# A change to a kernel

A Trainium2 kernel in Tile for eight cores. Each change is traced through the code before it is run; then its result is given, and at the end why.

## The inputs

From the reference program:

~~~python
kernel_name = 'mk_prb_d1_jaxref_r2_07ff84'
_drawn_inputs = setup_float32
def setup_float32(seed: int=0):
    np.random.seed(seed)
    _w = jnp.asarray
    def _L0_attn_setup():
        import jax, jax.numpy as jnp
        import numpy as np
        N_HEAD = 16
        Q_DIM = 64
        V_DIM = 64
        WINDOW = 129
        DIL = 1
        key = jax.random.key(0)
        ks = jax.random.split(key, 9)
        B, N, E = (1, 1024, 512)
        s = 0.02
        return {'x': jax.random.normal(ks[0], (B, N, E), jnp.float32), 'Wq': jax.random.normal(ks[1], (E, N_HEAD * Q_DIM), jnp.float32) * s, 'bq': jax.random.normal(ks[2], (N_HEAD * Q_DIM,), jnp.float32) * s, 'Wk': jax.random.normal(ks[3], (E, N_HEAD * Q_DIM), jnp.float32) * s, 'bk': jax.random.normal(ks[4], (N_HEAD * Q_DIM,), jnp.float32) * s, 'Wv': jax.random.normal(ks[5], (E, N_HEAD * V_DIM), jnp.float32) * s, 'bv': jax.random.normal(ks[6], (N_HEAD * V_DIM,), jnp.float32) * s, 'Wo': jax.random.normal(ks[7], (N_HEAD * V_DIM, E), jnp.float32) * s, 'bo': jax.random.normal(ks[8], (E,), jnp.float32) * s}
    _L0_attn_in = _L0_attn_setup()
    def _L0_ffn_setup():
        import jax, jax.numpy as jnp
        import numpy as np
        D_MODEL = 512
        M = 64
        INNER = 16
        key = jax.random.key(0)
        ks = jax.random.split(key, 9)
        def init(k, shape, fan_in):
            bound = 1.0 / np.sqrt(fan_in)
            return jax.random.uniform(k, shape, jnp.float32, -bound, bound)
        x = jax.random.normal(ks[0], (16, 2048, D_MODEL), dtype=jnp.float32)
        Win = init(ks[1], (D_MODEL, M), D_MODEL)
        bin_ = init(ks[2], (M,), D_MODEL)
        W1 = init(ks[3], (M, INNER), 1)
        b1 = init(ks[4], (M, INNER), 1)
        W2 = init(ks[5], (M, INNER), INNER)
        b2 = init(ks[6], (M,), INNER)
        Wout = init(ks[7], (M, D_MODEL), M)
        bout = init(ks[8], (D_MODEL,), M)
        return {'x': x, 'Win': Win, 'bin_': bin_, 'W1': W1, 'b1': b1, 'W2': W2, 'b2': b2, 'Wout': Wout, 'bout': bout}
    _L0_ffn_in = _L0_ffn_setup()
    _d = {'L0_attn_x': _L0_attn_in['x'], 'L0_attn_Wq': _L0_attn_in['Wq'], 'L0_attn_bq': _L0_attn_in['bq'], 'L0_attn_Wk': _L0_attn_in['Wk'], 'L0_attn_bk': _L0_attn_in['bk'], 'L0_attn_Wv': _L0_attn_in['Wv'], 'L0_attn_bv': _L0_attn_in['bv'], 'L0_attn_Wo': _L0_attn_in['Wo'], 'L0_attn_bo': _L0_attn_in['bo'], 'L0_ffn_Win': _L0_ffn_in['Win'], 'L0_ffn_bin_': _L0_ffn_in['bin_'], 'L0_ffn_W1': _L0_ffn_in['W1'], 'L0_ffn_b1': _L0_ffn_in['b1'], 'L0_ffn_W2': _L0_ffn_in['W2'], 'L0_ffn_b2': _L0_ffn_in['b2'], 'L0_ffn_Wout': _L0_ffn_in['Wout'], 'L0_ffn_bout': _L0_ffn_in['bout']}
    _x0 = _d['L0_attn_x']
    _d['L0_attn_x'] = jax.random.normal(jax.random.fold_in(jax.random.key(0), 1), (8, 1024, 512), dtype=_x0.dtype)
    del _x0
    return _d
def setup_float32(seed=0):
    import zlib
    import numpy as np
    out = dict(_drawn_inputs(seed))
    spreads = {}
    factors = {'L0_attn_bq': 25.596,
     'L0_attn_bk': 41.617,
     'L0_attn_bv': 4.228,
     'L0_attn_bo': 3.025,
     'L0_ffn_bin_': 8.0}
    for name, (base, spread) in spreads.items():
        noise = np.random.default_rng([zlib.crc32(name.encode()), seed]).standard_normal(out[name].shape)
        drawn = base * np.exp(spread * noise) if base else spread * noise
        out[name] = jnp.asarray(drawn.astype(out[name].dtype))
    for name, factor in factors.items():
        out[name] = (out[name] * factor).astype(out[name].dtype)
    return out
def setup_inputs():
    return {k: jnp.asarray(v).astype(jnp.bfloat16) for k, v in setup_float32(0).items()}
~~~

## The kernel

This version passes the check below.

~~~python
import concourse.bass as bass
import concourse.tile as tile
from concourse import mybir
from concourse.libnrt import PhysicalAddress, get_dma_mask_from_physical, logical_to_physical_core_id
from concourse.masks import make_identity
BF = mybir.dt.bfloat16
F32 = mybir.dt.float32
AF = mybir.ActivationFunctionType
ALU = mybir.AluOpType
AX = mybir.AxisListType
ENG = mybir.EngineType
def input_shard_spec():
    return {"L0_attn_x": (("core_a", "core_b", "hbm"), None, None)}
def root_of(arm):
    rank = arm.logical % 8
    return rank, logical_to_physical_core_id(arm.logical - rank, arm.node_id_4)
def kernel(tc, ins, outs):
    nc = tc.nc
    out = outs[0]
    g = {k.replace("L0_attn_", "").replace("L0_ffn_", ""): v for k, v in ins.items()}
    N, E = 1024, 512
    groups = [list(range(8))]
    nc.scalar.preload_act_table_set("natural_log_exp_and_others")
    with (
        tc.sbuf_pool(name="const", bufs=1) as cp,
        tc.sbuf_pool(name="work", bufs=2) as wp,
        tc.psum_pool(name="ps", bufs=2) as pp,
        tc.psum_pool(name="psacc", bufs=1) as pa,
    ):
        x_sb = cp.tile([128, 8, E], BF, name="x_sb")
        wv = cp.tile([128, 4, 1024], BF, name="wv")
        wq = cp.tile([128, 4, 1024], BF, name="wq")
        wk = cp.tile([128, 4, 1024], BF, name="wk")
        wo = cp.tile([128, 8, E], BF, name="wo")
        win = cp.tile([128, 4, 64], BF, name="win")
        woa = cp.tile([128, E], BF, name="woa")
        wob = cp.tile([128, E], BF, name="wob")
        brow = cp.tile([32, 128], BF, name="brow")
        bcol = cp.tile([128, 32], F32, name="bcol")
        w12 = cp.tile([128, 3, 16], BF, name="w12")
        fcol = cp.tile([128, 2], BF, name="fcol")
        ident = cp.tile([128, 128], BF, name="ident")
        ones = cp.tile([128, 64], BF, name="ones")
        halves = cp.tile([128, 2], BF, name="halves")
        eps = cp.tile([128, 1], F32, name="eps")
        c768 = cp.tile([128, 1], F32, name="c768")
        xnT = cp.tile([128, 4, 64 + N], BF, name="xnT")
        V = cp.tile([128, 9, 1024], BF, name="V")
        qT = cp.tile([128, 8, N], BF, name="qT")
        kT = cp.tile([128, 8, 64 + N + 64], BF, name="kT")
        make_identity(nc, ident[:])
        nc.vector.memset(eps[:], 1e-5)
        nc.vector.memset(c768[:], 768.0)
        nc.vector.memset(ones[:], 1.0)
        nc.vector.memset(halves[:], 0.0)
        nc.vector.memset(halves[0:64, 0:1], 1.0)
        nc.vector.memset(halves[64:128, 1:2], 1.0)
        xv = g["x"][0].rearrange("(t p) e -> p t e", p=128)
        wr = {n: g[n][:, :].rearrange("(k p) f -> p k f", p=128) for n in ("Wv", "Wk", "Wq", "Wo", "Win")}
        dma, gdma = nc.sync.dma_start, nc.gpsimd.dma_start
        dma(out=x_sb[:, 0:1, :], in_=xv[:, 0:1, :])
        dma(out=x_sb[:, 1:2, :], in_=xv[:, 1:2, :])
        dma(out=wv[:, :, 0:512], in_=wr["Wv"][:, :, 0:512])
        dma(out=x_sb[:, 2:4, :], in_=xv[:, 2:4, :])
        dma(out=x_sb[:, 4:8, :], in_=xv[:, 4:8, :])
        dma(out=win[:], in_=wr["Win"])
        dma(out=wv[:, :, 512:], in_=wr["Wv"][:, :, 512:])
        dma(out=wk[:], in_=wr["Wk"])
        dma(out=wq[:], in_=wr["Wq"])
        for h in range(2):
            sl = slice(64 * h, 64 * h + 64)
            for j, n in enumerate(("W1", "b1", "W2")):
                gdma(out=w12[sl, j, :], in_=g[n][:, :])
            for j, n in enumerate(("bin_", "b2")):
                gdma(out=fcol[sl, j : j + 1], in_=g[n][:].unsqueeze(1))
        for j, n in enumerate(("bq", "bk", "bv")):
            gdma(out=brow[8 * j : 8 * j + 8, :], in_=g[n][:].rearrange("(a b) -> a b", b=128))
        for j, n in enumerate(("bo", "bout")):
            gdma(out=brow[24 + 4 * j : 28 + 4 * j, :], in_=g[n][:].rearrange("(a b) -> a b", b=128))
        dma(out=wo[:], in_=wr["Wo"])
        dma(out=woa[0:64, :], in_=g["Wout"][:, :])
        dma(out=wob[64:128, :], in_=g["Wout"][:, :])
        nc.gpsimd.memset(V[0:64, 0, :], 0.0)
        nc.gpsimd.memset(V[64:128, 8, :], 0.0)
        nc.gpsimd.memset(kT[:, :, 0:64], 0.0)
        nc.gpsimd.memset(kT[:, :, 64 + N :], 0.0)
        nc.gpsimd.memset(woa[64:128, :], 0.0)
        nc.gpsimd.memset(wob[0:64, :], 0.0)
        bvT = cp.tile([128, 8], BF, name="bvT")
        bocol = cp.tile([128, 4], F32, name="bocol")
        ccol = cp.tile([128, 4], BF, name="ccol")
        crow = cp.tile([4, 128], BF, name="crow")
        C = cp.tile([128, 8, 8], F32, name="C")
        s_sb = cp.tile([128, 512], BF, name="s_sb")
        gacc = cp.tile([128, 512], F32, name="gacc")
        gT = cp.tile([128, 512], BF, name="gT")
        w12f = cp.tile([128, 3, 16], F32, name="w12f")
        gcon = cp.tile([128, 3], F32, name="gcon")
        gcb = cp.tile([128, 16], F32, name="gcb")
        cb = cp.tile([128, E], BF, name="cb")
        esum = cp.tile([128, 32], F32, name="esum")
        recv = cp.tile([128, 8, 7, E], BF, name="recv")
        xns = {}
        def stats(t):
            st = wp.tile([128, 6], F32, name="st")
            mv = wp.tile([128, 2], F32, name="mv")
            rs = wp.tile([128, 1], F32, name="rs")
            nc.vector.bn_stats(st[:], x_sb[:, t, :])
            nc.vector.bn_aggr(mv[:], st[:])
            nc.scalar.activation(rs[:], mv[:, 1:2], AF.Ln, bias=eps[:])
            nc.scalar.activation(rs[:], rs[:], AF.Exp, scale=-0.5)
            xns[t] = mv, rs
        segp = pa.tile([128, 4, 16], F32, name="segp", tag="num")
        def norm_tile(t):
            mv, rs = xns.pop(t)
            xn = wp.tile([128, E], BF, name="xn")
            nc.vector.tensor_scalar(xn[:], x_sb[:, t, :], mv[:, 0:1], rs[:], ALU.subtract, ALU.mult)
            pt = pp.tile([128, 4, 128], BF, name="pt", tag="mm")
            for k in range(4):
                nc.tensor.transpose(pt[:, k, :], xn[:, k * 128 : (k + 1) * 128], ident[:])
            for k in range(4):
                nc.tensor.matmul(
                    segp[:, k, 2 * t : 2 * t + 2], xn[:, k * 128 : (k + 1) * 128], halves[:], start=True, stop=True
                )
            nc.scalar.copy(xnT[:, :, 64 + t * 128 : 192 + t * 128], pt[:])
            if t == 7:
                nc.scalar.copy(xnT[:, :, 0:64], pt[:, :, 64:128])
        def bias_cols():
            pb = pp.tile([128, 32], BF, name="pb", tag="mm")
            nc.tensor.transpose(pb[:], brow[:], ident[0:32, 0:32])
            nc.vector.tensor_copy(bcol[:], pb[:])
            nc.vector.tensor_copy(bvT[:], pb[:, 16:24])
            nc.vector.tensor_tensor(bocol[:], bcol[:, 24:28], bcol[:, 28:32], ALU.add)
        def v_half(t, c, copy):
            p = pp.tile([128, 512], F32, name="pv", tag="mm")
            for k in range(4):
                nc.tensor.matmul(
                    p[:], xnT[:, k, t * 128 : t * 128 + 128], wv[:, k, c * 512 : c * 512 + 512],
                    start=k == 0, stop=k == 3,
                )
            sl = slice(c * 512, c * 512 + 512)
            if t == 0:
                copy(V[0:64, 8, sl], p[0:64, :])
                copy(V[64:128, 0, sl], p[64:128, :])
            else:
                copy(V[:, t, sl], p[:])
        def outside_sums():
            seg = cp.tile([128, 4, 18], F32, name="seg")
            nc.vector.memset(seg[:], 0.0)
            nc.vector.tensor_copy(seg[:, :, 1:17], segp[:])
            tot = cp.tile([128, 4], F32, name="tot")
            nc.vector.tensor_reduce(tot[:], seg[:], AX.X, ALU.add)
            pair = cp.tile([128, 4, 9], F32, name="pairs")
            sp2 = seg[:].rearrange("p k (a b) -> p k a b", b=2)
            nc.vector.tensor_tensor(pair[:], sp2[:, :, :, 0], sp2[:, :, :, 1], ALU.add)
            win8 = cp.tile([128, 4, 8], F32, name="win8")
            nc.vector.tensor_tensor(win8[:], pair[:, :, 0:8], pair[:, :, 1:9], ALU.add)
            xo = cp.tile([128, 4, 8], BF, name="xo")
            nc.vector.tensor_tensor(xo[:], tot[:].unsqueeze(2).broadcast_to((128, 4, 8)), win8[:], ALU.subtract)
            return xo
        def outside_v(xo):
            pc = pp.tile([128, 8, 8], F32, name="pc", tag="mm")
            for u in range(8):
                for k in range(4):
                    nc.tensor.matmul(
                        pc[:, u, :], wv[:, k, u * 128 : u * 128 + 128], xo[:, k, :], start=k == 0, stop=k == 3
                    )
            nc.vector.tensor_copy(C[:], pc[:])
        def qk_tile(w, b0, dst, off, u, lo, n, act=False):
            p = pp.tile([128, 512], F32, name="pqk", tag="mm")
            for k in range(4):
                nc.tensor.matmul(
                    p[:, :n], w[:, k, u * 128 : u * 128 + 128], xnT[:, k, 64 + lo : 64 + lo + n],
                    start=k == 0, stop=k == 3,
                )
            d, b = dst[:, u, off + lo : off + lo + n], bcol[:, b0 + u : b0 + u + 1]
            if act:
                nc.scalar.activation(d, p[:, :n], AF.Identity, bias=b)
            else:
                nc.vector.tensor_scalar(d, p[:, :n], b, None, ALU.add)
        def k_tile(u, lo, n, act=False):
            qk_tile(wk, 8, kT, 64, u, lo, n, act)
        def q_tile(u, lo, n, act=False):
            qk_tile(wq, 0, qT, 0, u, lo, n, act)
        def ffn_in():
            ps = pp.tile([128, 512], F32, name="ps", tag="mm")
            for k in range(4):
                for h in range(2):
                    nc.tensor.matmul(
                        ps[64 * h : 64 * h + 64, :], win[:, k, :], xnT[:, k, 64 + 512 * h : 576 + 512 * h],
                        start=k == 0, stop=k == 3, skip_group_check=True,
                    )
            nc.vector.tensor_copy(w12f[:], w12[:])
            nc.vector.tensor_scalar(w12f[:, 1, :], w12f[:, 1, :], -1.0, None, ALU.mult)
            nc.vector.tensor_copy(gcon[:, 0:2], fcol[:])
            nc.vector.tensor_tensor(gcb[:], w12[:, 1, :], w12[:, 2, :], ALU.mult)
            nc.vector.tensor_reduce(gcon[:, 2:3], gcb[:], AX.X, ALU.add)
            nc.vector.tensor_tensor(gcon[:, 2:3], gcon[:, 2:3], gcon[:, 1:2], ALU.add)
            nc.scalar.activation(s_sb[:], ps[:], AF.Identity, bias=gcon[:, 0:1])
        def ffn_hidden(h):
            uu = wp.tile([128, 512], BF, name="uu")
            nc.vector.tensor_scalar(
                uu[:], s_sb[:], w12f[:, 0, h : h + 1], w12f[:, 1, h : h + 1], ALU.mult, ALU.max
            )
            if h == 0:
                nc.vector.tensor_scalar(gacc[:], uu[:], w12f[:, 2, 0:1], gcon[:, 2:3], ALU.mult, ALU.add)
            else:
                nc.vector.scalar_tensor_tensor(
                    (gT if h == 15 else gacc)[:], uu[:], w12f[:, 2, h : h + 1], gacc[:], ALU.mult, ALU.add
                )
        def consts():
            pk = pp.tile([128, 4], F32, name="pk", tag="mm")
            for k in range(4):
                for u in range(8):
                    nc.tensor.matmul(
                        pk[:, k : k + 1], wo[:, u, k * 128 : k * 128 + 128], bvT[:, u : u + 1],
                        start=u == 0, stop=u == 7,
                    )
            nc.vector.tensor_tensor(ccol[:], pk[:], bocol[:], ALU.add)
        def consts_row():
            pr = pp.tile([4, 128], BF, name="pr", tag="mm")
            nc.tensor.transpose(pr[:], ccol[:], ident[:])
            nc.vector.tensor_copy(crow[:], pr[:])
        def consts_all():
            p = pp.tile([128, E], F32, name="pcb", tag="mm")
            for k in range(4):
                nc.tensor.matmul(
                    p[:, k * 128 : k * 128 + 128], ident[0:4, k : k + 1].broadcast_to((4, 128)), crow[:],
                    start=True, stop=True,
                )
            nc.vector.tensor_copy(cb[:], p[:])
        def bias_x(t):
            nc.gpsimd.tensor_tensor(x_sb[:, t, :], x_sb[:, t, :], cb[:], ALU.add)
        est = {}
        def scores(un):
            i, h = divmod(un, 2)
            sp = pa.tile([128, 2, 2, 512], F32, name="sp")
            for vv in range(2):
                for v in range(2):
                    u = 4 * h + 2 * vv + v
                    for s in range(2):
                        for r in range(2):
                            nc.tensor.matmul(
                                sp[:, r, vv, (2 * v + s) * 128 : (2 * v + s) * 128 + 128],
                                kT[64 * r : 64 * r + 64, u, (i + s) * 128 : (i + s) * 128 + 128],
                                qT[64 * r : 64 * r + 64, u, i * 128 : i * 128 + 128],
                                start=True, stop=True,
                            )
            e = wp.tile([128, 2, 4, 2, 128], BF, name="e", bufs=4)
            for vv in range(2):
                nc.scalar.activation(
                    e[:, :, 2 * vv : 2 * vv + 2, :, :].rearrange("p r v s q -> p r (v s q)"), sp[:, :, vv, :],
                    AF.Exp, accum_out=esum[:, 2 * un + vv : 2 * un + vv + 1],
                )
            for r in range(2):
                for s in range(2):
                    sg = 1 - 2 * s
                    nc.gpsimd.affine_select(
                        e[:, r, :, s, :], e[:, r, :, s, :], pattern=[[0, 4], [-sg, 128]],
                        compare_op=ALU.is_ge, fill=1.0, base=0, channel_multiplier=sg,
                    )
            est[un] = e
        def both_pieces(un):
            ez = wp.tile([128, 2, 4, 128], BF, name="ez")
            e = est[un]
            nc.vector.tensor_tensor(ez[:], e[:, :, :, 0, :], e[:, :, :, 1, :], ALU.add)
            est[un] = e, ez
        aT = {}
        nums = {}
        def attend(un):
            i, h = divmod(un, 2)
            e, ez = est.pop(un)
            num = pa.tile([128, 4, 128], F32, name="num")
            zp = pa.tile([128, 4, 128], F32, name="zp")
            for r in range(2):
                nc.tensor.matmul(
                    zp[64 * r : 64 * r + 64, :, :], ones[:], ez[:, r, :, :], start=True, stop=True,
                    skip_group_check=True,
                )
            for j in range(4):
                for s in range(2):
                    for r in range(2):
                        c0 = (2 * (4 * h + j) + r) * 64
                        nc.tensor.matmul(
                            num[64 * r : 64 * r + 64, j, :], V[:, i + s, c0 : c0 + 64], e[:, r, j, s, :],
                            start=s == 0, stop=s == 1, skip_group_check=True,
                        )
            L = wp.tile([128, 512], F32, name="L")
            R = wp.tile([128, 4, 128], F32, name="R")
            nc.scalar.activation(L[:], zp[:].rearrange("p a b -> p (a b)"), AF.Ln, bias=c768[:])
            nc.scalar.activation(R[:].rearrange("p a b -> p (a b)"), L[:], AF.Exp, scale=-1.0)
            nums[un] = num, R
        def finish(un):
            i, h = divmod(un, 2)
            num, R = nums.pop(un)
            if h == 0:
                aT[i] = wp.tile([128, 8, 128], BF, name="aT")
            for j in range(4):
                u = 4 * h + j
                nc.vector.scalar_tensor_tensor(
                    aT[i][:, u, :], num[:, j, :], C[:, u, i : i + 1], R[:, j, :], ALU.add, ALU.mult
                )
        ot = {}
        def project(i, cols=((0, 512),)):
            wo_f = woa if i < 4 else wob
            o = wp.tile([128, E], BF, name="o", bufs=3)
            for c0, n in cols:
                p = pp.tile([128, 512], F32, name="po", tag="mm")
                nc.tensor.matmul(
                    p[:, :n], gT[:, (i % 4) * 128 : (i % 4) * 128 + 128], wo_f[:, c0 : c0 + n], start=True, stop=False
                )
                for u in range(8):
                    nc.tensor.matmul(p[:, :n], aT[i][:, u, :], wo[:, u, c0 : c0 + n], start=False, stop=u == 7)
                nc.vector.tensor_tensor(o[:, c0 : c0 + n], p[:, :n], x_sb[:, i, c0 : c0 + n], ALU.add)
            ot[i] = o
            aT.pop(i)
        def send(cc, i, c0=0, n=E, sem=None):
            rows, cols = slice(i * 128, i * 128 + 128), slice(c0, c0 + n)
            sem = cc.sems[i] if sem is None else sem
            o = ot[i]
            nc.sync.dma_start(out=out[0, rows, cols], in_=o[:, cols])
            for arm in tc.SwitchCoreId([ENG.Pool, ENG.SP], n=256):
                rank, root = root_of(arm)
                pa0 = PhysicalAddress.from_phys(root % 128, node_id=arm.node_id_4)
                if rank:
                    cc.remote_dma(
                        recv[:, i, rank - 1, cols], o[:, cols], remote_sem=sem, pid=pa0.pnc, routing_id=pa0.rid,
                        dma_engine_mask=get_dma_mask_from_physical(int(arm) % 128, root),
                    )
                else:
                    inc = 0
                    for r in range(1, 8):
                        src = logical_to_physical_core_id(arm.logical + r, arm.node_id_4)
                        inc += bin(get_dma_mask_from_physical(src, root)).count("1")
                    if i == 0:
                        cc.wait_entry_barrier(synchronizes=[recv[:]])
                    cc.wait_inc(sem, inc, acquire=[recv[:, i, :, cols]])
                    nc.sync.dma_start(
                        out=out[1:8, rows, cols].rearrange("b p e -> p b e"), in_=recv[:, i, :, cols]
                    )
        with tc.manual_schedule(engines={ENG.PE, ENG.SP, ENG.Pool, ENG.Activation, ENG.DVE}):
            warm = pp.tile([128, 512], F32, name="warm", tag="mm")
            for _ in range(20):
                nc.tensor.matmul(warm[:, 0:128], ident[:], ident[:], start=True, stop=True)
            vc = nc.scalar.copy
            stats(0)
            stats(1)
            norm_tile(0)
            norm_tile(1)
            for t in (1, 2, 3):
                v_half(t, 0, vc)
                if t < 3:
                    stats(t + 1)
                    norm_tile(t + 1)
            for t in range(4, 8):
                stats(t)
                norm_tile(t)
            v_half(4, 0, vc)
            ffn_in()
            v_half(0, 0, vc)
            hidden = iter(range(16))
            for t in (1, 2, 3, 4, 0):
                v_half(t, 1, vc)
                ffn_hidden(next(hidden))
            bias_cols()
            for u in range(8):
                k_tile(u, 0, 512, True)
                ffn_hidden(next(hidden))
            xo = outside_sums()
            for u in range(4):
                q_tile(u, 0, 512, u % 2 == 0)
                for h in [h for _, h in zip(range(1), hidden)]:
                    ffn_hidden(h)
            scores(0)
            for u in range(4, 8):
                q_tile(u, 0, 512)
            scores(1)
            outside_v(xo)
            consts()
            both_pieces(0)
            lo4, hi4 = range(4), range(4, 8)
            def quad(f, lo, us, n=256):
                return [(4 * n, lambda u=u: f(u, lo, n)) for u in us]
            def vs(t):
                return [(2048, lambda c=c: v_half(t, c, nc.vector.tensor_copy)) for c in range(2)]
            fill = (
                quad(k_tile, 512, lo4) + quad(k_tile, 512, hi4) + quad(q_tile, 512, lo4) + quad(q_tile, 512, hi4)
                + quad(k_tile, 768, lo4) + vs(5) + quad(k_tile, 768, hi4) + quad(q_tile, 768, lo4, 128)
                + vs(6) + quad(q_tile, 768, hi4, 128) + quad(q_tile, 896, lo4, 128) + vs(7)[:1]
                + quad(q_tile, 896, hi4, 128) + vs(7)[1:]
            )
            amount = {0: 4, 1: 4, 2: 2, 3: 5, 4: 2, 5: 5, 6: 2, 7: 5, 8: 2, 9: 5, 10: 2, 11: 4}
            done = 0
            goal = 0
            with tc.collective(replica_groups=groups, shared_outs=[recv[:]], sems=9) as cc:
                for p in range(16):
                    i, h = divmod(p, 2)
                    if p < 14:
                        scores(p + 2)
                    if h == 1 and i >= 1:
                        send(cc, i - 1)
                    if p == 0:
                        consts_row()
                    goal += 1024 * amount.get(p, 9)
                    first = True
                    while fill and done + fill[0][0] <= goal:
                        n, f = fill.pop(0)
                        f()
                        done += n
                        if first and p:
                            finish(p - 1)
                            first = False
                    if first and p:
                        finish(p - 1)
                    if p == 0:
                        consts_all()
                    if p < 8:
                        bias_x(p)
                    if p < 15:
                        both_pieces(p + 1)
                    attend(p)
                    if h == 0 and i >= 1:
                        project(i - 1)
                finish(15)
                project(7, ((0, 256), (256, 256)))
                send(cc, 7, 0, 256)
                send(cc, 7, 256, 256, cc.sems[8])
~~~

## The check

Each version is built for the chip and then run in the instruction-level simulator with its race detector on. The run must end, and the outputs must be finite and agree with the reference within bounds. A version can fail by a data race, a semaphore race, a deadlock, NaN or inf, wrong values, a read of memory that it has not written, or a refusal by the build. The simulator fills memory that was never written with NaN and refuses most reads of bytes that still belong to an earlier tile. Tile gives a tile its slot at its first write; tiles of one tag take their slots in the order in which the code first writes them, while other ready work may be reordered; a deadlock over slots is found when the kernel is built.

## Change 1, to the kernel above

~~~diff
--- before.py
+++ after.py
@@ -267,16 +267,23 @@
             est[un] = e, ez
         aT = {}
         nums = {}
-        def attend(un):
-            i, h = divmod(un, 2)
-            e, ez = est.pop(un)
-            num = pa.tile([128, 4, 128], F32, name="num")
+        def denominators(un):
+            e, ez = est[un]
             zp = pa.tile([128, 4, 128], F32, name="zp")
             for r in range(2):
                 nc.tensor.matmul(
                     zp[64 * r : 64 * r + 64, :, :], ones[:], ez[:, r, :, :], start=True, stop=True,
                     skip_group_check=True,
                 )
+            L = wp.tile([128, 512], F32, name="L")
+            R = wp.tile([128, 4, 128], F32, name="R")
+            nc.scalar.activation(L[:], zp[:].rearrange("p a b -> p (a b)"), AF.Ln, bias=c768[:])
+            nc.scalar.activation(R[:].rearrange("p a b -> p (a b)"), L[:], AF.Exp, scale=-1.0)
+            nums[un] = R
+        def numerators(un):
+            i, h = divmod(un, 2)
+            e, _ = est.pop(un)
+            num = pa.tile([128, 4, 128], F32, name="num")
             for j in range(4):
                 for s in range(2):
                     for r in range(2):
@@ -285,14 +292,7 @@
                             num[64 * r : 64 * r + 64, j, :], V[:, i + s, c0 : c0 + 64], e[:, r, j, s, :],
                             start=s == 0, stop=s == 1, skip_group_check=True,
                         )
-            L = wp.tile([128, 512], F32, name="L")
-            R = wp.tile([128, 4, 128], F32, name="R")
-            nc.scalar.activation(L[:], zp[:].rearrange("p a b -> p (a b)"), AF.Ln, bias=c768[:])
-            nc.scalar.activation(R[:].rearrange("p a b -> p (a b)"), L[:], AF.Exp, scale=-1.0)
-            nums[un] = num, R
-        def finish(un):
-            i, h = divmod(un, 2)
-            num, R = nums.pop(un)
+            R = nums.pop(un)
             if h == 0:
                 aT[i] = wp.tile([128, 8, 128], BF, name="aT")
             for j in range(4):
@@ -343,18 +343,22 @@
             for _ in range(20):
                 nc.tensor.matmul(warm[:, 0:128], ident[:], ident[:], start=True, stop=True)
             vc = nc.scalar.copy
-            stats(0)
-            stats(1)
+            for t in range(3):
+                stats(t)
             norm_tile(0)
             norm_tile(1)
-            for t in (1, 2, 3):
-                v_half(t, 0, vc)
-                if t < 3:
-                    stats(t + 1)
-                    norm_tile(t + 1)
+            v_half(1, 0, vc)
+            norm_tile(2)
+            stats(3)
+            v_half(2, 0, vc)
+            stats(4)
+            norm_tile(3)
+            stats(5)
+            v_half(3, 0, vc)
             for t in range(4, 8):
-                stats(t)
                 norm_tile(t)
+                if t < 6:
+                    stats(t + 2)
             v_half(4, 0, vc)
             ffn_in()
             v_half(0, 0, vc)
@@ -395,6 +399,7 @@
             with tc.collective(replica_groups=groups, shared_outs=[recv[:]], sems=9) as cc:
                 for p in range(16):
                     i, h = divmod(p, 2)
+                    denominators(p)
                     if p < 14:
                         scores(p + 2)
                     if h == 1 and i >= 1:
@@ -402,26 +407,19 @@
                     if p == 0:
                         consts_row()
                     goal += 1024 * amount.get(p, 9)
-                    first = True
                     while fill and done + fill[0][0] <= goal:
                         n, f = fill.pop(0)
                         f()
                         done += n
-                        if first and p:
-                            finish(p - 1)
-                            first = False
-                    if first and p:
-                        finish(p - 1)
                     if p == 0:
                         consts_all()
                     if p < 8:
                         bias_x(p)
                     if p < 15:
                         both_pieces(p + 1)
-                    attend(p)
+                    numerators(p)
                     if h == 0 and i >= 1:
                         project(i - 1)
-                finish(15)
                 project(7, ((0, 256), (256, 256)))
                 send(cc, 7, 0, 256)
                 send(cc, 7, 256, 256, cc.sems[8])
~~~

### Trace

1. The diff, hunk by hunk.
 - `attend` is split. `denominators(un)` reads `est[un]` without popping, writes `zp` (PSUM, pool `pa`, one slot), then `L` and `R` (pool `wp`, two slots each), and stores `nums[un] = R`.
 - `numerators(un)` pops `est`, writes `num` (tag "num", one slot), pops `R` and runs the old `finish` body into `aT`.
 - The prologue becomes `stats(0..2)`, `norm_tile(0)`, `norm_tile(1)`, `v_half(1)`, `norm_tile(2)`, `stats(3)`, and so on. Tags touched: `st`, `mv`, `rs`, `xn`, PSUM tag "mm" and `segp`.
 - The loop calls `denominators(p)` at the top of the trip.
 - The `finish(p - 1)` calls, `attend(p)` and `finish(15)` go; `numerators(p)` stands where `attend(p)` stood.

2. Names and tuples. At p=0, `both_pieces(0)` ran before the loop, so `est[0]` is `(e, ez)` when `e, ez = est[un]` unpacks it. At p=7, `both_pieces(7)` ran in trip 6. At p=15 it ran in trip 14, under `if p < 15`. `numerators(p)` then finds both `est[p]` and `nums[p]`. No name is missing.

3. `ez`, two slots. Trip p reads `ez(p)` in `denominators(p)` and later writes `ez(p+1)`. The write of `ez(p+1)` takes the slot of `ez(p-1)`, whose reader ran in trip p-1. For p=1, `ez(2)` takes the slot of `ez(0)`, last read in trip 0. This closes with a slot to spare.

4. `e`, four slots. In trip p the live tiles are p, p+1 and, after `scores(p + 2)`, p+2. `e(p)` is last read by the `num` matmuls at the end of trip p. Three live tiles fit in `bufs=4`.

5. `zp`, `L`, `R`. Does `zp(p)` wait for anything later? Its slot is freed by the Ln of trip p-1, earlier on ScalarE. `R(p)` takes the slot of `R(p-2)`, read by the `scalar_tensor_tensor` of trip p-2. On TensorE, `zp(p)` needs `ez(p)` from VectorE, which needs the `affine_select` results of `scores(p)`; that was issued in trip p-2, or before the loop for p=0 and 1. ScalarE runs Ln(p) and Exp(p) before the Exps of `scores(p+2)`, and nothing they need comes from those scores. There is no cycle here.

6. `num`, one slot, shared with `segp` by `tag="num"`. `segp` is last read in `outside_sums`, well before the loop. `num(p)` needs the four VectorE reads of `num(p-1)`, which end trip p-1 on that queue before `project`'s add. Those reads need `R(p-1)` and `C`; `outside_v(xo)` writes `C` before the loop. The second input from PSUM is absent: `num` is PSUM, while `C` and `R` are SBUF. The start partitions of all inputs are 0.

7. `aT`, two slots. `aT[i]` is first written at p=2i, before `project(i - 1)` reads `aT[i-1]` in the same trip. Its slot belonged to `aT[i-2]`, read by `project(i-2)` at p=2i-2. For i=2 that is p=2, before p=4. At the end, `project(7)` follows `numerators(15)`, which has written `aT[7]` for u=4..7. The removed `finish(15)` leaves no gap.

8. Fill work. `V[:, i + s, ...]` in `numerators(p)` stands where `attend(p)` read it, and the fill list and its goals are unchanged. The `finish` calls removed from the fill loop were VectorE work with tile dependencies only. `send(cc, i - 1)` at p=2i+1 still follows `project(i - 1)` at p=2i, and semaphore counts are untouched.

9. The prologue: how many `mv` and `rs` tiles are live? Both come from `wp`, opened with `bufs=2`, and neither `wp.tile([128, 2], F32, name="mv")` nor `wp.tile([128, 1], F32, name="rs")` overrides that. `mv(t)` and `rs(t)` are read last by `tensor_scalar(xn[:], x_sb[:, t, :], mv[:, 0:1], rs[:], ...)` in `norm_tile(t)`.
 In the old order, stats 0 and 1 fill two slots; `norm_tile(0)` and `norm_tile(1)` follow before `stats(2)`. The most live at once was two.
 In the new order, `stats(0)` takes slot 0, `stats(1)` slot 1, and `stats(2)` needs a third before any `norm_tile`.

10. Following `stats(2)` on VectorE. `bn_stats(2)` writes `st(2)` in the slot of `st(0)`, already read by `bn_aggr(0)`, so it can proceed. `bn_aggr(mv[:], st[:])` for t=2 is the first write of `mv(2)` and needs the slot of `mv(0)`. That slot is released only after `tensor_scalar` of `norm_tile(0)`, its last reader. That instruction is also on VectorE and stands after `bn_aggr(2)` in the code.

11. Could `tensor_scalar(0)` go ahead of `bn_aggr(2)`? It is ready once `rs(0)` is done, so a free scheduler could issue it first. The code runs under `tc.manual_schedule(engines={ENG.PE, ENG.SP, ENG.Pool, ENG.Activation, ENG.DVE})`, which lists VectorE; its name says the written order is the schedule for those engines. The body of `manual_schedule` is not printed, so this is the one reading the verdict rests on. The Trainium skill's PSUM page states that the VectorE queue is strict FIFO, so the chip will not move it either. With written order, `bn_aggr(2)` waits for `tensor_scalar(0)`, which waits behind `bn_aggr(2)`: a cycle on one engine.

12. `rs(2)` on ScalarE has the same shape: the Ln writes the slot of `rs(0)`, freed by that same `tensor_scalar(0)`. It offers no way out.

13. Later prologue trips. After `norm_tile(0)` and `norm_tile(1)` the live set would be {2}; after `norm_tile(2)` and `stats(3)`, {3}; `stats(4)` gives {3,4}; `norm_tile(3)` and `stats(5)` give {4,5}; in the `for t in range(4, 8)` loop, `norm_tile(4)` then `stats(6)` gives {5,6}, and `norm_tile(5)` then `stats(7)` gives {6,7}. Only the opening triple exceeds two.

14. Weighing. The attention split closes on every slot and name. The opening `for t in range(3): stats(t)` asks for three `mv` and three `rs` tiles from two slots, with the releasing read behind the blocked write on VectorE. Under the manual order this should meet every schedule and be found as a slot deadlock when the kernel is built. The remaining doubt is whether the builder lets the ready `tensor_scalar(0)` go first. The forecast is a deadlock.

Verdict before the run: it deadlocks (chance of passing: 12 in 100).

### Result

The version deadlocked.

~~~text
concourse.bass_interp.DeadlockException: Deadlock detected!
Tile mv_224 (needed by I-227, InstBNStatsAggregate from kernel.py::109) is waiting for a slot of tag 'mv' (without tag= or offset=, a tile's tag is its name) of pool 'work' (bufs=2); all of that tag's slots are held by mv_210, mv_217.
If the tiles on a line above must be live at the same time, raise bufs= for their tag or give some of them another tag.
Core 0, ins I-228, InstActivation from kernel.py::110 deadlocked waiting for instruction I-227, InstBNStatsAggregate from kernel.py::109 to complete in instruction I-228
Core 0, ins I-229, InstActivation from kernel.py::111 deadlocked waiting for instruction I-228, InstActivation from kernel.py::110 to complete in instruction I-229
Core 0, ins I-231, InstTensorScalarPtr from kernel.py::117 deadlocked waiting for instruction I-227, InstBNStatsAggregate from kernel.py::109 to start in instruction I-231
Core 0, ins I-233, InstMatmult from kernel.py::120 deadlocked waiting for instruction I-231, InstTensorScalarPtr from kernel.py::117 to complete in instruction I-233
Core 0, ins I-234, InstMatmult from kernel.py::120 deadlocked waiting for instruction I-231, InstTensorScalarPtr from kernel.py::117 to complete in instruction I-234
Core 0, ins I-234, InstMatmult from kernel.py::120 deadlocked waiting for instruction I-233, InstMatmult from kernel.py::120 to start in instruction I-234
Core 0, ins I-235, InstMatmult from kernel.py::120 deadlocked waiting for instruction I-233, InstMatmult from kernel.py::120 to start in instruction I-235
Core 0, ins I-236, InstMatmult from kernel.py::120 deadlocked waiting for instruc
~~~

## Trying a fix

Steps 9 to 12 found this fault: mv_224 is the `mv` tile of `stats(2)`, mv_210 and mv_217 are those of 0 and 1, and I-231 is the releasing `tensor_scalar`, behind I-227. The repair needs three slots for `mv`, and for `rs`, which would stop next.

~~~diff
--- before.py
+++ after.py
@@ -104,6 +104,6 @@
         def stats(t):
             st = wp.tile([128, 6], F32, name="st")
-            mv = wp.tile([128, 2], F32, name="mv")
-            rs = wp.tile([128, 1], F32, name="rs")
+            mv = wp.tile([128, 2], F32, name="mv", bufs=3)
+            rs = wp.tile([128, 1], F32, name="rs", bufs=3)
             nc.vector.bn_stats(st[:], x_sb[:, t, :])
             nc.vector.bn_aggr(mv[:], st[:])
~~~

Three statistics pairs now fit before `norm_tile(0)`, and no later point of the prologue holds more than two. `st` needs no third slot, since `bn_aggr` reads it at once. The new slots add 12 bytes per partition before padding, a small cost in a nearly full SBUF. The split of `attend` has never run past this deadlock and could hide another fault, but its slots close in order, so a pass is likely. Chance of passing: 90 in 100.

The patched version passed the check.

The pass confirms that three slots for `mv` end the deadlock, and that the split of `attend` runs with it. The simulator ran it, not a chip. The patch cures the fault and gives up nothing but 12 bytes per partition before padding. The `rs` half was not tested alone, and "which would stop next" is false: the Ln of `stats(2)` would wait on ScalarE for `tensor_scalar(0)`, which needs only `rs(0)` from ScalarE and runs on VectorE.

## Why change 1 failed

The message gives the rule: when live tiles hold all slots of a tag, the next first write waits for a release, and here the releasing read stood behind that write on one engine. The passing kernel used the same two slots, but ran `stats(0)`, `stats(1)`, `norm_tile(0)`, `norm_tile(1)` before `stats(2)`, so at most two `mv` tiles were live.

On a chip. The build stops while the instructions are being ordered, so no program exists and nothing reaches a chip.

The trace in hindsight. Steps 9 and 10 decided it, with the written order of step 11: three `mv` tiles from two slots, with the releasing `tensor_scalar` behind the blocked `bn_aggr`.

Step 11 rested on the unprinted body of `manual_schedule`; the result settles that doubt, since I-231 waits for I-227 to start. Step 12 is false. It gives `rs` the same shape, but its blocked write is the Ln on ScalarE, while `tensor_scalar(0)` stands on VectorE, so once `bn_aggr(2)` has a slot nothing closes a second cycle. The message names no `rs` tile; the patched version widens `rs` too, and a version that widens `mv` alone was not run. The closures of steps 2 to 8 on the attention split agree with the patched version, which keeps that split.

To carry over. When a change issues producers further ahead under a manual schedule, count per tag how many tiles are first written before the oldest one's last reader in written order, and compare that with the `bufs` of the tag. An excess is a deadlock when neither that reader nor the last reader of any other tile holding a slot of the tag can run until the blocked write has, as when all of them stand behind it on one queue.
